# A change to a kernel

A Trainium2 kernel in raw Bass. Each change is traced through the code before it is run; then its result is given, and at the end why.

## The inputs

From the reference program:

~~~python
kernel_name = 'mk_xattn_ffn_d1_seqx_r4_750c02'
~~~

The reference program's inputs, by name, type and shape:

~~~text
x: float32 [16, 128, 512]
ctx_2048: float32 [16, 128, 512]
L0_xattn_w_in: float32 [384, 128]
L0_xattn_b_in: float32 [384]
L0_xattn_w_out: float32 [128, 128]
L0_xattn_b_out: float32 [128]
L0_xattn_w_ct: float32 [128, 128]
L0_xattn_b_ct: float32 [128]
L0_ffn_Wr: float32 [16, 512]
L0_ffn_bias: float32 [16]
L0_ffn_Wg: float32 [16, 512, 256]
L0_ffn_Wu: float32 [16, 512, 256]
L0_ffn_Wd: float32 [16, 256, 512]
L0_ffn_sWg: float32 [512, 256]
L0_ffn_sWu: float32 [512, 256]
L0_ffn_sWd: float32 [256, 512]
~~~

## The kernel

This version passes the check below. Parts that the changes do not touch are left out, as marked.

~~~python
from contextlib import ExitStack
import concourse.bass as bass
from concourse import mybir
F32 = mybir.dt.float32
BF16 = mybir.dt.bfloat16
FR = mybir.dt.float32r
I32 = mybir.dt.int32
ALU = mybir.AluOpType
ACT = mybir.ActivationFunctionType
AX = mybir.AxisListType
P = 128
SEQS, T = 16, 512
HEADS, D = 8, 16
LOCAL = 64
QB = T // P
EPS = 1e-5
EXPERTS, INNER = 16, 256
TOKENS = SEQS * P
GROUP = 64
SUB = P // GROUP
SLOTS = 2 * TOKENS // GROUP + EXPERTS - 1
BLOCKS = -(-SLOTS // SUB)
Q_PARTS = (0, 0, 1, 0, 1, 2)
K_PARTS = (0, 1, 0, 2, 1, 0)
STACK = 6 * D
UNITS = 2 * QB
RING = 4
WD_RING = 3
FIRST_UNIT, LAST_UNIT = -26, UNITS * (SEQS - 1) + 40
DRAIN, DRAINED = UNITS * (SEQS - 1) + 20, 6
SECOND_NORM = -10
MASKED = -1e38
C_ID, C_IOTA, C_REV, C_TILE, C_ONE, C_ROW1, C_SPARE, C_HALF, C_END = 0, 128, 256, 272, 304, 320, 321, 322, 323
B_ID, B_MASK, B_TRI, B_ONES, B_SEL, B_ZERO, B_END = 0, 128, 384, 512, 640, 896, 1152
W_Q, W_K, W_V, W_O, W_CT, W_R, W_BIAS, W_END = 0, 128, 256, 384, 640, 768, 832, 840
BQ, BK, BV0, BV1, BO, BCT, BR = range(W_BIAS, W_BIAS + 7)
TABLE = 5 * BLOCKS
AT_COUNT = SEQS * EXPERTS
AT_TABLE = AT_COUNT + EXPERTS
class Turn:
    def __init__(self, first, trip, step):
        self.first, self.trip, self.step = first, trip, step
        self.n = first if isinstance(trip, int) and trip == 0 else trip * step + first
        self.buf = first % step
        self.round = trip + first // step
    def plus(self, d):
        return Turn(self.first + d, self.trip, self.step)
def after(eng, sem, count):
    if isinstance(count, int) and count <= 0:
        return
    eng.wait_ge(sem, count)
def at(unit, offset):
    n, rest = divmod(unit - offset, UNITS)
    return n if rest == 0 and 0 <= n < SEQS else None
def piece(unit, offset):
    n, j = divmod(unit - offset, UNITS)
    return (n, j) if 0 <= n < SEQS else None
def window(block):
    lo, hi = max(0, P * block - LOCAL), min(T, P * block + P + LOCAL)
    return lo, hi - lo, lo - (P * block - LOCAL)
def xattn_moe_kernel(nc, x, ctx_in, const_f, const_b, w_small, w_gu, w_d, sw_gu, sw_d, out):
    es = ExitStack()
    with es:
        def sb(name, shape, dt=F32):
            return es.enter_context(nc.sbuf_tensor(name, shape, dt))
        def sem(name):
            return es.enter_context(nc.semaphore(name))
        xn_rows = nc.dram_tensor("xn_rows", (TOKENS, T), F32).ap()
        out_rows = out.rearrange("a p t -> (a p) t")
        X = sb("X", [P, SEQS, T])
        swgu = sb("swgu", [P, 4, 512])
# ... lines 72 to 79 left out
        act_in = sb("act_in", [P, 2, INNER])
        y_out = sb("y_out", [P, 2, T])
        used = [0]
        def over(shape, dt=F32):
# ... lines 84 to 96 left out
        qstack = [over([HEADS, T], BF16) for _ in range(RING)]
        kstack = [over([HEADS, T], BF16) for _ in range(RING)]
        vaug = [over([QB, HEADS, 32]) for _ in range(3)]
        enc = [over([T]) for _ in range(2)]
        xn1 = [over([T]) for _ in range(3)]
        qparts = over([3, T], BF16)
        kparts = over([3, T], BF16)
        qres = over([T])
        kres = over([T])
        cb_f = wgu[:, used[0]:used[0] + B_END]
        probs = [over([4, 2 * P]) for _ in range(4)]
        ounorm = [over([T]) for _ in range(2)]
        onorm = [over([T]) for _ in range(2)]
        dens = over([HEADS * T // P])
        recips = over([HEADS * T // P])
        recip_res = over([HEADS * T // P])
        recip_parts = over([3, HEADS * T // P], BF16)
        recip_rows = over([T], BF16)
        gated = over([T])
        rowmaxes = [over([HEADS, QB]) for _ in range(2)]
        mres = over([HEADS * QB])
        mparts = over([3, HEADS * QB], BF16)
        mrows = over([P], BF16)
        wsm = over([W_END])
        beff = over([1])
        stats = over([2, 6])
        moments = over([2, 2])
        rstd = over([2])
        shift = over([2])
        epsd = over([2])
        xn2 = sb("xn2", [P, T])
        xn2T = sb("xn2T", [P, 4, P])
        ones_f = sb("ones_f", [EXPERTS, P])
        warm = sb("warm", [EXPERTS, 1])
        bias_diag = sb("bias_diag", [EXPERTS, EXPERTS])
        bias_rows = sb("bias_rows", [P, EXPERTS])
        top = sb("top", [P, 2, SEQS])
        pick = sb("pick", [P, 2, SEQS])
        hot = sb("hot", [P, 2, SEQS, EXPERTS], BF16)
        tmp = sb("tmp", [P, SEQS, EXPERTS])
        member = sb("member", [P, SEQS, EXPERTS], BF16)
        count = sb("count", [P, 4, EXPERTS])
        count_i = sb("count_i", [P, EXPERTS], I32)
        small = sb("small", [P, 6, SEQS * 2])
        small_i = sb("small_i", [P, 2, SEQS * 2], I32)
        gate_parts = sb("gate_parts", [P, 3, SEQS * 2], BF16)
        gate_res = sb("gate_res", [P, SEQS * 2])
        expert_of = sb("expert_of", [P, BLOCKS * SUB])
        expert_i = sb("expert_i", [P, BLOCKS * SUB], I32)
        slot = sb("slot", [P, 4, BLOCKS])
        gather_i = sb("gather_i", [P, BLOCKS], I32)
        scatter_i = sb("scatter_i", [P, BLOCKS], I32)
        scatter_1 = sb("scatter_1", [GROUP, BLOCKS], I32)
        order = sb("order", [P, BLOCKS * SUB])
        order_i = sb("order_i", [P, BLOCKS * SUB], I32)
        place_i = sb("place_i", [P, BLOCKS * SUB], I32)
        need_i = sb("need_i", [P, BLOCKS * SUB], I32)
        last_i = sb("last_i", [P, EXPERTS], I32)
        gate_of = sb("gate_of", [P, BLOCKS])
        vals = sb("vals", [P, 2 * SEQS, 5])
        wd = X[:, 0:2 * WD_RING, :].rearrange("p a n -> p (a n)")
        wd_half = X[:, 6:8, :], swd
        gu_half = X[:, 8:16, :].rearrange("p (a c) n -> p a (c n)", a=2)
        scratch = X[:, 0:4, :].rearrange("p a t -> p (a t)")
        hot_row = scratch[:, 0:512].bitcast(BF16).rearrange("p (q r) -> p q r", q=8)
        hot_col = scratch[:, 512:512 + 4 * TABLE].bitcast(BF16).rearrange("p (q g b) -> p q g b", q=8, g=5)
        before = X[:, 4:7, :].rearrange("p a t -> p (a t)")[:, 0:SLOTS * EXPERTS].rearrange("p (b e) -> p b e", b=SLOTS)
        table = scratch[:, 1500:1500 + TABLE]
        hot_block = scratch[:, 1750:1750 + 4 * BLOCKS].bitcast(BF16).rearrange("p (q b) -> p q b", q=8)
        bank = [es.enter_context(nc.psum_tensor(f"bank{i}", [P, 512], F32)) for i in range(8)]
        s1, s2, oacc, misc = bank[0:2], bank[2:4], bank[4:6], bank[6:8]
        consts_in, bands_in, weights_in, shared_in = (
            sem(s) for s in ("consts_in", "bands_in", "weights_in", "shared_in"))
        x_in = [sem(f"x_in{i}") for i in range(3)]
        enc_in = [sem(f"enc_in{i}") for i in range(2)]
        q_in = [sem(f"q_in{i}") for i in range(RING)]
        k_in = [sem(f"k_in{i}") for i in range(RING)]
        max_in = [sem(f"max_in{i}") for i in range(RING)]
        xn_stored = [sem(f"xn_stored{i}") for i in range(3)]
        experts_in = sem("experts_in")
        rows_in = [sem(f"rows_in{i}") for i in range(3)]
        wd_in, wd_copied = sem("wd_in"), sem("wd_copied")
        y_stored = [sem(f"y_stored{i}") for i in range(2)]
        gathered = [sem(f"gathered{i}") for i in range(3)]
        added = [sem(f"added{i}") for i in range(2)]
        spare_stored = sem("spare_stored")
        scatter_moved = sem("scatter_moved")
        setup = sem("setup")
        ones_set, ones_in = sem("ones_set"), sem("ones_in")
        beff_mm, beff_ready = sem("beff_mm"), sem("beff_ready")
        diag_ready, bias_mm, bias_ready = sem("diag_ready"), sem("bias_mm"), sem("bias_ready")
        stats1, mom1, eps1, rstd1, shift1, xn1_ready = (
            sem(s) for s in ("stats1", "mom1", "eps1", "rstd1", "shift1", "xn1_ready"))
        stats2, mom2, eps2, rstd2, shift2, xn2_ready = (
            sem(s) for s in ("stats2", "mom2", "eps2", "rstd2", "shift2", "xn2_ready"))
        q_mm, k_mm, v_mm = sem("q_mm"), sem("k_mm"), sem("v_mm")
        q_p1, q_res, q_p2, q_p3 = sem("q_p1"), sem("q_res"), sem("q_p2"), sem("q_p3")
        k_p1, k_res, k_p2, k_p3 = sem("k_p1"), sem("k_res"), sem("k_p2"), sem("k_p3")
        v_ready = sem("v_ready")
        s1_ready, rowmax = sem("s1_ready"), sem("rowmax")
        m_step, m_mm, m_rows = sem("m_step"), sem("m_mm"), sem("m_rows")
        s2_ready, exp_ready, pv_done = sem("s2_ready"), sem("exp_ready"), sem("pv_done")
        o_copied = [sem(f"o_copied{i}") for i in range(2)]
        dens_in = [sem(f"dens_in{i}") for i in range(3)]
        recips_in = [sem(f"recips_in{i}") for i in range(3)]
        den_mm, recip_step, o_ready = sem("den_mm"), sem("recip_step"), sem("o_ready")
        cut_ready = sem("cut_ready")
        proj_mm, relu_ready, gated_ready = sem("proj_mm"), sem("relu_ready"), sem("gated_ready")
        ct_mm, x2_ready = sem("ct_mm"), sem("x2_ready")
        xt_mm, xt_ready, l_mm, l_ready = (sem(s) for s in ("xt_mm", "xt_ready", "l_mm", "l_ready"))
        t_mm, t_ready, gu_mm, silu_ready, act_ready, at_mm, at_ready, dn_mm, y_ready = (
            sem(s) for s in ("t_mm", "t_ready", "gu_mm", "silu_ready", "act_ready", "at_mm", "at_ready",
                             "dn_mm", "y_ready"))
        route, shifted, exp_done = sem("route"), sem("shifted"), sem("exp_done")
        half_ready, last_half = sem("half_ready"), sem("last_half")
        member_ready, rank_mm, hot_blocks, hot_ready, table_mm, tables_ready = (
            sem(s) for s in ("member_ready", "rank_mm", "hot_blocks", "hot_ready", "table_mm", "tables_ready"))
        ident = cf[:, C_ID:C_ID + P]
        identb = cb[:, B_ID:B_ID + P]
        def mask(blk):
            lo, w, off = window(blk)
            return cb[:, B_MASK + off:B_MASK + off + w]
        STACK_DMAS = 6 * 16
        DVE, PE, POOL, SP, SCALAR = (sem(f"passed_{e}") for e in ("dve", "pe", "pool", "sp", "scalar"))
        def stand(eng, own, sem, count):
            after(eng, sem, count)
            if not isinstance(count, int):
                eng.sem_inc(own, 1)
        block = es.enter_context(nc.Block())
        @block.sync
        def _(sp):
            def load_x(n):
                sp.dma_start(X[:, n, :], x[n]).then_inc(x_in[n % 3], 16)
            load_x(0)
            sp.dma_start(cf[:], const_f).then_inc(consts_in, 16)
            sp.dma_start(wsm, w_small).then_inc(weights_in, 16)
            load_x(1)
            sp.dma_start(cb_f, const_b).then_inc(bands_in, 16)
            def send_q(n, groups):
                for g in groups:
                    sp.dma_start(qstack[n % RING][g:STACK:STACK // D, :, :],
                                 qparts[:, Q_PARTS[g], :]).then_inc(q_in[n % RING], 16)
            def send_k(n, groups):
                for g in groups:
                    sp.dma_start(kstack[n % RING][g:STACK:STACK // D, :, :],
                                 kparts[:, K_PARTS[g], :]).then_inc(k_in[n % RING], 16)
            def denominators(n, g):
                sp.wait_ge(o_copied[g], n + 1)
                sp.dma_start(dens[64 * g:64 * g + 64, :], ounorm[g][D:P:32, :]).then_inc(dens_in[n % 3], 16)
            def load_expert(e):
                sp.dma_start(wgu[:, e * 2048:(e + 1) * 2048], w_gu[:, e, :]).then_inc(experts_in, 16)
            def step(U):
                if (n := at(U, 21)) is not None:
                    denominators(n, 0)
                    denominators(n, 1)
                if (n := at(U, 24)) is not None:
                    sp.wait_ge(recip_step, 5 * (n + 1))
                    for p in range(3):
                        sp.dma_start(recip_rows[HEADS * p:HEADS * p + HEADS, :],
                                     recip_parts[:, p, :]).then_inc(recips_in[n % 3], 16)
                if (n := at(U, 9)) is not None:
                    sp.wait_ge(m_rows, n + 1)
                    sp.dma_start(qstack[n % RING][STACK:STACK + 3, :, :], mrows[0:96, :]).then_inc(max_in[n % RING], 16)
                if (n := at(U, -11)) is not None:
                    after(sp, s2_ready, 2 * UNITS * (n - RING + 1))
                    sp.wait_ge(q_p1, n + 1)
                    send_q(n, (0,))
                if (n := at(U, 37)) is not None:
                    sp.wait_ge(xn2_ready, n + 1)
                    sp.dma_start(xn_rows[P * n:P * n + P, :], xn2[:]).then_inc(xn_stored[n % 3], 16)
                if (n := at(U, -10)) is not None:
                    send_q(n, (1, 3))
                if (n := at(U, -9)) is not None:
                    sp.wait_ge(q_p2, n + 1)
                    send_q(n, (2, 4))
                if (n := at(U, -7)) is not None:
                    sp.wait_ge(q_p3, n + 1)
                    send_q(n, (5,))
                    sp.wait_ge(k_p1, n + 1)
                    send_k(n, (0,))
                if (n := at(U, 25)) is not None:
                    after(sp, gated_ready, n - 1)
                    sp.dma_start(enc[n % 2], ctx_in[n]).then_inc(enc_in[n % 2], 16)
                if (n := at(U, -6)) is not None:
                    send_k(n, (2, 5))
                    sp.wait_ge(k_p2, n + 1)
                    send_k(n, (1,))
                if (n := at(U, -5)) is not None:
                    send_k(n, (4,))
                    sp.wait_ge(k_p3, n + 1)
                    send_k(n, (3,))
                if (n := at(U, -33)) is not None and n >= 2:
                    load_x(n)
                for c in range(4):
                    if U == UNITS * (2 + c) + 6:
                        sp.dma_start(swgu[:, c, :], sw_gu[:, c, :]).then_inc(shared_in, 16)
                for c in range(2):
                    if U == UNITS * (6 + c) + 6:
                        sp.dma_start(swd[:, c, :], sw_d[:, c, :]).then_inc(shared_in, 16)
                for k, unit in enumerate((25, 27, 30, 33)):
                    if at(U, unit) == SEQS - 1:
                        sp.wait_ge(s2_ready, 2 * UNITS * SEQS)
                        load_expert(2 * k)
                        load_expert(2 * k + 1)
            for U in range(FIRST_UNIT, LAST_UNIT + 1):
                step(U)
            sp.wait_ge(l_ready, SEQS)
            for b in range(3):
                sp.wait_ge(xn_stored[b], 16 * len(range(b, SEQS, 3)))
            for e in range(2 * RING, EXPERTS):
                sp.wait_ge(silu_ready, e - 2 * RING + 1)
                load_expert(e)
            sp.wait_ge(tables_ready, 1)
            sp.dma_start(scatter_1[:], scatter_i[GROUP:P, :]).then_inc(scatter_moved, 16)
            sp.wait_ge(y_ready, SEQS // 2)
            for e in range(EXPERTS):
                if e >= WD_RING:
                    done = sp.value_load(last_i[0:1, e - WD_RING:e - WD_RING + 1], min_val=SEQS, max_val=SEQS + BLOCKS)
                    stand(sp, SP, dn_mm, done)
                sp.dma_start(wd[:, e % WD_RING * 1024:(e % WD_RING + 1) * 1024], w_d[e]).then_inc(wd_in, 16)
                sp.wait_ge(wd_in, 16 * (e + 1))
        @block.gpsimd
        def _(pool):
            v = nc.gpsimd
            def inverse_deviation(which, n, mom, eps, out_sem):
                pool.wait_ge(mom, n + 1)
                v.tensor_scalar(epsd[:, which:which + 1], moments[:, which, 1:2], EPS, None,
                                ALU.add).then_inc(eps, 1)
                pool.wait_ge(eps, n + 1)
                v.tensor_tensor(rstd[:, which:which + 1], epsd[:, which:which + 1],
                                cf[:, C_HALF:C_HALF + 1], ALU.pow).then_inc(out_sem, 1)
            def mean_shift(which, n, rstd_sem, out_sem):
                pool.wait_ge(rstd_sem, n + 1)
                v.tensor_scalar(shift[:, which:which + 1], moments[:, which, 0:1], rstd[:, which:which + 1],
                                -1.0, ALU.mult, ALU.mult).then_inc(out_sem, 1)
            def third_part(n, res, to, p2_sem, p3_sem):
                pool.wait_ge(p2_sem, n + 1)
                v.tensor_tensor(to[:, 2, :], res, to[:, 1, :], ALU.subtract).then_inc(p3_sem, 1)
            def split_reciprocals(n):
                pool.wait_ge(recip_step, 5 * n + 1)
                v.tensor_copy(recip_parts[:, 0, :], recips).then_inc(recip_step, 1)
                pool.wait_ge(recip_step, 5 * n + 2)
                v.tensor_tensor(recip_res, recips, recip_parts[:, 0, :], ALU.subtract).then_inc(recip_step, 1)
                pool.wait_ge(recip_step, 5 * n + 3)
                v.tensor_copy(recip_parts[:, 1, :], recip_res).then_inc(recip_step, 1)
                pool.wait_ge(recip_step, 5 * n + 4)
                v.tensor_tensor(recip_parts[:, 2, :], recip_res, recip_parts[:, 1, :],
                                ALU.subtract).then_inc(recip_step, 1)
            def split_max(n):
                tops = rowmaxes[n % 2].rearrange("p a b -> p (a b)")
                after(pool, m_mm, n)
                pool.wait_ge(rowmax, 2 * UNITS * (n + 1))
                v.tensor_copy(mparts[:, 0, :], tops).then_inc(m_step, 1)
                pool.wait_ge(m_step, 4 * n + 1)
                v.tensor_tensor(mres, tops, mparts[:, 0, :], ALU.subtract).then_inc(m_step, 1)
                pool.wait_ge(m_step, 4 * n + 2)
                v.tensor_copy(mparts[:, 1, :], mres).then_inc(m_step, 1)
                pool.wait_ge(m_step, 4 * n + 3)
                v.tensor_tensor(mparts[:, 2, :], mres, mparts[:, 1, :], ALU.subtract).then_inc(m_step, 1)
            def cut_band(n, j):
                _, w, off = window(j // 2)
                pool.wait_ge(exp_ready, 2 * UNITS * n + 2 * j + 2)
                before, behind = probs[j % 4][:, :, 0:P - off], probs[j % 4][:, :, P - off:w]
                v.affine_select(out=before, in_=before, compare_op=ALU.is_ge, fill=0.0, base=off,
                                pattern=[[0, 4], [1, P - off]], channel_multiplier=-1)
                v.affine_select(out=behind, in_=behind, compare_op=ALU.is_ge, fill=0.0, base=0,
                                pattern=[[0, 4], [-1, w - P + off]],
                                channel_multiplier=1).then_inc(cut_ready, 1)
            def gate(n):
                pool.wait_ge(relu_ready, n + 1)
                pool.wait_ge(enc_in[n % 2], 16 * (n // 2 + 1))
                v.tensor_tensor(gated, gated, enc[n % 2], ALU.mult).then_inc(gated_ready, 1)
            def step(U):
# ... lines 370 to 385 left out
                if (n := at(U, -7)) is not None:
                    third_part(n, kres, kparts, k_p2, k_p3)
            v.memset(kstack[0][STACK:STACK + 3, :, :], -1.0).then_inc(ones_set, 1)
            pool.wait_ge(ones_set, 1)
            pool.wait_ge(consts_in, 16)
# ... lines 391 to 393 left out
            def gather(j):
                held = (SEQS + j) % 3
                pool.wait_ge(t_mm, SEQS + j - 2)
                nc.gpsimd.indirect_dma_start(
                    rows[:, held, :], None, xn_rows[:, :],
                    bass.IndirectOffsetOnAxis(ap=gather_i[:, j:j + 1], axis=0),
                    bounds_check=TOKENS - 1, oob_is_err=True).then_inc(gathered[held], 16)
            def add_group(j, g):
                seen = pool.value_load(order_i[0:1, SUB * j + g:SUB * j + g + 1], min_val=16, max_val=16 * BLOCKS)
# ... lines 403 to 413 left out
                nc.gpsimd.indirect_dma_start(
                    out_rows[:, :], bass.IndirectOffsetOnAxis(ap=to[0:GROUP, j:j + 1], axis=0),
                    y_out[GROUP * g:GROUP * g + GROUP, j % 2, :], None, bounds_check=TOKENS - 1,
                    oob_is_err=False, compute_op=ALU.add).then_inc(added[j % 2], 16)
            AHEAD = 5
            for j in range(AHEAD):
                gather(j)
            pool.wait_ge(spare_stored, 16)
            for b in range(2):
                pool.wait_ge(y_stored[b], 16 * (SEQS // 2))
# ... lines 424 to 432 left out
        def _(pe):
# ... lines 434 to 436 left out
            def fold_biases():
                for g in range(2):
                    last = mm(oacc[0][:, 0:1], wsm[:, W_O + P * g:W_O + P * g + P], wsm[:, BV0 + g:BV0 + g + 1],
                              start=(g == 0), stop=(g == 1))
                last.then_inc(beff_mm, 1)
                pe.wait_ge(setup, 4)
                pe.wait_ge(diag_ready, 1)
                mm(oacc[1][:, 0:EXPERTS], ones_f[:], bias_diag[:], start=True, stop=True).then_inc(bias_mm, 1)
            def scores(n, j, half):
                blk, hg = j // 2, j % 2
                lo, w, _ = window(blk)
                if j == 0 and half == 0:
                    pe.wait_ge(q_in[n % RING], STACK_DMAS * (n // RING + 1))
                    pe.wait_ge(k_in[n % RING], STACK_DMAS * (n // RING + 1))
                after(pe, rowmax, 2 * UNITS * n + 2 * j + half - 1)
                for i in range(2):
                    h = 4 * hg + 2 * half + i
                    last = mm(s1[half][:, 256 * i:256 * i + w],
                              qstack[n % RING][0:STACK, h, P * blk:P * blk + P],
                              kstack[n % RING][0:STACK, h, lo:lo + w], start=True, stop=True)
                last.then_inc(s1_ready, 1)
            def shifted_scores(n, j, half):
                blk, hg = j // 2, j % 2
                lo, w, _ = window(blk)
                if j == 0 and half == 0:
                    if n == 0:
                        pe.wait_ge(ones_set, 1)
# ... lines 464 to 467 left out
                for i in range(2):
                    h = 4 * hg + 2 * half + i
                    last = mm(s2[half][:, 256 * i:256 * i + w],
                              kstack[n % RING][0:STACK + 3, h, P * blk:P * blk + P],
                              qstack[n % RING][0:STACK + 3, h, lo:lo + w], start=True, stop=True)
                last.then_inc(s2_ready, 1)
            def attend_values(n, j):
# ... lines 475 to 477 left out
                if j == 0:
                    pe.wait_ge(v_ready, n + 1)
                if n == 0 and j == 0:
                    pe.wait_ge(beff_ready, 1)
                    pe.wait_ge(bias_ready, 1)
# ... lines 483 to 489 left out
            def project_q(n):
                pe.wait_ge(xn1_ready, n + 1)
                if n >= 5:
                    pe.wait_ge(o_ready, 2 * (n - 5) + 1)
                else:
                    after(pe, v_ready, n - 1)
                    after(pe, q_res, n)
                mm(misc[0][:], wsm[:, W_Q:W_Q + P], xn1[n % 3], start=True, stop=True).then_inc(q_mm, 1)
            def project_k(n):
                if n >= 5:
                    pe.wait_ge(relu_ready, n - 4)
                else:
                    after(pe, m_rows, n - 2)
                    after(pe, k_res, n)
                mm(misc[1][:], wsm[:, W_K:W_K + P], xn1[n % 3], start=True, stop=True).then_inc(k_mm, 1)
            def project_v(n):
                after(pe, x2_ready, n - 3)
                pe.wait_ge(q_res, min(n + 2, SEQS))
                for k in range(QB):
                    last = mm(misc[0][:, P * k:P * k + P], xn1[n % 3][:, P * k:P * k + P], wsm[:, W_V:W_V + P],
                              start=True, stop=True)
                last.then_inc(v_mm, 1)
            def turn_max(n):
                if n == 0:
                    pe.wait_ge(setup, 6)
                pe.wait_ge(m_step, 4 * (n + 1))
                pe.wait_ge(k_res, min(n + 3, SEQS))
                after(pe, relu_ready, n - 2)
                nc.tensor.transpose(misc[1][:].bitcast(BF16)[0:96, 0:P],
                                    mparts.rearrange("p a b -> p (a b)"), identb).then_inc(m_mm, 1)
            def spread_reciprocals(n):
                pe.wait_ge(recips_in[n % 3], 48 * (n // 3 + 1))
                pe.wait_ge(v_ready, min(n + 4, SEQS))
                after(pe, x2_ready, n)
                pe.wait_ge(m_rows, min(n + 3, SEQS))
                after(pe, relu_ready, n)
                for g in range(2):
                    mm(misc[g][:], cb[0:3 * HEADS, B_SEL + P * g:B_SEL + P * g + P], recip_rows[0:3 * HEADS, :],
                       start=True, stop=True).then_inc(den_mm, 1)
            def project_out(n, g):
                pe.wait_ge(o_ready, 2 * n + 2)
                last = mm(misc[1][:], wsm[:, W_O + P * g:W_O + P * g + P], onorm[g], start=(g == 0), stop=(g == 1))
                if g == 1:
                    last.then_inc(proj_mm, 1)
            def mix_channels(n):
                pe.wait_ge(gated_ready, n + 1)
                after(pe, l_ready, n)
                pe.wait_ge(q_res, min(n + 6, SEQS))
                mm(misc[0][:], wsm[:, W_CT:W_CT + P], gated, start=True, stop=True).then_inc(ct_mm, 1)
            def turn_xn2(n):
                pe.wait_ge(xn2_ready, n + 1)
                pe.wait_ge(q_res, min(n + 7, SEQS))
                pe.wait_ge(o_ready, min(2 * n + 3, 2 * SEQS))
                for k in range(4):
                    last = nc.tensor.transpose(misc[0][:, P * k:P * k + P], xn2[:, P * k:P * k + P], ident)
                last.then_inc(xt_mm, 1)
            def router(n):
                pe.wait_ge(xt_ready, n + 1)
                for k in range(4):
                    last = mm(misc[0][:, 0:EXPERTS], xn2T[:, k, :], wsm[:, W_R + 16 * k:W_R + 16 * k + 16],
                              start=(k == 0), stop=(k == 3))
                last.then_inc(l_mm, 1)
            def step(U):
# ... lines 553 to 557 left out
                if p := piece(U, -1):
                    scores(*p, 1)
                if (p := piece(U, 14)) and p[1] % 2 == 0:
                    attend_values(p[0], p[1])
                    attend_values(p[0], p[1] + 1)
# ... lines 563 to 607 left out
            def half_gate_up(k, half):
                pe.wait_ge(t_ready, k.n + 1)
                after(pe, act_ready, k.n - 1)
                for c in (2 * half, 2 * half + 1):
                    last = mm(gb[k.buf][:], rowsT[:, k.buf, c, :], swgu[:, c, :], start=(c == 0), stop=(c == 3))
                if half == 1:
                    last.then_inc(gu_mm, 1)
# ... lines 615 to 625 left out
            def gate_up(k, between=None):
                pe.wait_ge(t_ready, k.n + 1)
                after(pe, act_ready, k.n - 1)
                for c in range(4):
                    last = mm(gb[k.buf][:], rowsT[:, k.buf, c, :], swgu[:, c, :], start=(c == 0), stop=(c == 3))
                    if c == 2 and between:
                        turn_act(between)
                last.then_inc(gu_mm, 1)
            def first_expert(k):
                return pe.value_load(expert_i[0:1, bass.ds((k.n - SEQS) * SUB, 1)], min_val=0, max_val=EXPERTS - 1)
# ... lines 636 to 645 left out
            def turn_act(k):
                pe.wait_ge(act_ready, k.n + 1)
                after(pe, at_ready, k.n - 1)
                for c in range(2):
                    o = INNER * k.buf + P * c
                    last = nc.tensor.transpose(ab[:, o:o + P], act_in[:, k.buf, P * c:P * c + P], ident)
                last.then_inc(at_mm, 1)
            def down(k, out_bank=None):
                to = yb[k.buf] if out_bank is None else out_bank
                pe.wait_ge(at_ready, k.n + 1)
                after(pe, y_ready, k.n - 1)
                for c in range(2):
                    last = mm(to[:], actT[:, k.buf, c, :], swd[:, c, :], start=(c == 0), stop=(c == 1))
                last.then_inc(dn_mm, 1)
            def wd_place(k):
                return pe.value_load(place_i[0:1, (k.n - SEQS) * SUB:(k.n - SEQS) * SUB + 1], min_val=0,
                                     max_val=WD_RING - 1)
# ... lines 663 to 684 left out
            def chunk(trip):
                pe.wait_ge(hot_ready, trip + 1)
                for q in range(8):
                    last = mm(rb[:, AT_TABLE:AT_TABLE + TABLE], hot_row[:, q, :], hot_col[:, q, :, :].rearrange("p g b -> p (g b)"),
                              start=(trip == 0 and q == 0), stop=(trip == 3 and q == 7))
                last.then_inc(table_mm, 1)
            for U in range(FIRST_UNIT, LAST_UNIT + 1):
                step(U)
            pe.wait_ge(l_ready, SEQS)
            def pe_step(k):
                gate_up(k, k.plus(-1))
                turn_rows(k.plus(1), not (isinstance(k.n, int) and k.n == SEQS - 1))
                down(k.plus(-1))
            def routed_step(k, expert, place):
# ... lines 699 to 733 left out
        def _(act):
            act.wait_ge(setup, 4)
            nc.scalar.activation(warm[:], ones_f[:, 0:1], ACT.Identity)
            act.wait_ge(consts_in, 16)
            def copy_ones():
                act.wait_ge(ones_set, 1)
                for b in range(1, RING):
                    act.dma_start(kstack[b][STACK:STACK + 3, :, :],
                                  kstack[0][STACK:STACK + 3, :, :]).then_inc(ones_in, 16)
            def biases_out():
                act.wait_ge(beff_mm, 1)
                nc.scalar.activation(beff, oacc[0][:, 0:1], ACT.Identity, bias=wsm[:, BO:BO + 1]).then_inc(beff_ready, 1)
                act.wait_ge(bias_mm, 1)
                nc.scalar.copy(bias_rows[:], oacc[1][:, 0:EXPERTS]).then_inc(bias_ready, 1)
            def normalise1(n):
                act.wait_ge(shift1, n + 1)
                after(act, v_mm, n - 2)
                nc.scalar.activation(xn1[n % 3], X[:, n, :], ACT.Identity, bias=shift[:, 0:1],
                                     scale=rstd[:, 0:1]).then_inc(xn1_ready, 1)
            def normalise2(n):
                act.wait_ge(shift2, n + 1)
                if n >= 1:
                    act.wait_ge(xn_stored[(n - 1) % 3], 16 * ((n - 1) // 3 + 1))
                after(act, xt_mm, n)
                nc.scalar.activation(xn2[:], X[:, n, :], ACT.Identity, bias=shift[:, 1:2],
                                     scale=rstd[:, 1:2]).then_inc(xn2_ready, 1)
            def first_q(n):
                act.wait_ge(q_mm, n + 1)
                if n >= 1:
                    act.wait_ge(q_in[(n - 1) % RING], STACK_DMAS * ((n - 1) // RING + 1))
                nc.scalar.activation(qparts[:, 0, :], misc[0][:], ACT.Identity, bias=wsm[:, BQ:BQ + 1]).then_inc(q_p1, 1)
            def second_q(n):
                act.wait_ge(q_res, n + 1)
                nc.scalar.copy(qparts[:, 1, :], qres).then_inc(q_p2, 1)
            def first_k(n):
                act.wait_ge(k_mm, n + 1)
                if n >= 1:
                    act.wait_ge(k_in[(n - 1) % RING], STACK_DMAS * ((n - 1) // RING + 1))
                nc.scalar.activation(kparts[:, 0, :], misc[1][:], ACT.Identity, bias=wsm[:, BK:BK + 1]).then_inc(k_p1, 1)
            def second_k(n):
                act.wait_ge(k_res, n + 1)
                nc.scalar.copy(kparts[:, 1, :], kres).then_inc(k_p2, 1)
            def values_out(n):
                act.wait_ge(v_mm, n + 1)
                after(act, pv_done, UNITS * (n - 2))
                nc.scalar.copy(vaug[n % 3][:, :, :, 0:D].rearrange("p b h d -> p (b h) d"),
                               misc[0][:].rearrange("p (g d) -> p g d", d=D)).then_inc(v_ready, 1)
            def exponentials(n, j):
                _, w, _ = window(j // 2)
                after(act, pv_done, UNITS * n + j - 3)
                for half in range(2):
                    act.wait_ge(s2_ready, 2 * UNITS * n + 2 * j + half + 1)
                    nc.scalar.activation(
                        probs[j % 4][:, 2 * half:2 * half + 2, 0:w],
                        s2[half][:].rearrange("p (j c) -> p j c", j=2)[:, :, 0:w],
                        ACT.Exp, scale=D ** -0.5).then_inc(exp_ready, 1)
            def copy_out(n, hg):
                act.wait_ge(pv_done, UNITS * n + UNITS - 1 + hg)
                after(act, o_ready, 2 * n)
                nc.scalar.copy(ounorm[hg], oacc[hg][:]).then_inc(o_copied[hg], 1)
            def rectify(n):
                act.wait_ge(proj_mm, n + 1)
                after(act, ct_mm, n)
                nc.scalar.activation(gated, misc[1][:], ACT.Relu, bias=beff).then_inc(relu_ready, 1)
            def xn2_out(n):
                act.wait_ge(xt_mm, n + 1)
                after(act, l_mm, n)
                nc.scalar.copy(xn2T[:].rearrange("p a b -> p (a b)"), misc[0][:]).then_inc(xt_ready, 1)
            def step(U):
                if (n := at(U, 30)) is not None:
                    rectify(n)
                if (n := at(U, 39)) is not None:
                    xn2_out(n)
                if (n := at(U, -12)) is not None:
                    first_q(n)
                if (n := at(U, 36)) is not None:
                    normalise2(n)
                if (n := at(U, -11)) is not None:
                    second_q(n)
                if (n := at(U, -8)) is not None:
                    first_k(n)
                if (n := at(U, -7)) is not None:
                    second_k(n)
                    if n == 0:
                        biases_out()
                        copy_ones()
                        act.dma_start(out_rows[TOKENS:TOKENS + P, :], y_out[:, 1, :]).then_inc(spare_stored, 16)
                if (n := at(U, 2)) is not None:
                    values_out(n)
                n = 1 if U == SECOND_NORM else at(U, -21)
                if n is not None and (n != 1 or U == SECOND_NORM):
                    normalise1(n)
                    if n == 0:
                        act.wait_ge(weights_in, 16)
                        nc.scalar.activation(bias_diag[:], cf[0:EXPERTS, C_ID:C_ID + EXPERTS], ACT.Copy,
                                             scale=wsm[0:EXPERTS, BR:BR + 1]).then_inc(diag_ready, 1)
                if (n := at(U, 21)) is not None:
                    copy_out(n, 0)
                    copy_out(n, 1)
                if p := piece(U, 11):
                    exponentials(*p)
                if U == DRAIN - 4:
                    for k in range(3):
                        act.wait_ge(xn_stored[k], 16)
                        load_rows(Turn(k, 0, 2))
                drain_shared(U - DRAIN)
            def drain_shared(i):
                b, rest = divmod(i - 2, 3)
                if rest == 0 and 0 < b < DRAINED:
                    act_copy(Turn(b - 1, 0, 2))
                if rest == 0 and 0 <= b < DRAINED:
                    silu(Turn(b, 0, 2))
                if i == 0:
                    rows_copy(Turn(0, 0, 2))
                if rest == 0 and 0 <= b < DRAINED:
                    rows_copy(Turn(b + 1, 0, 2))
                b, rest = divmod(i + 9, 3)
                if rest == 0 and 3 <= b <= DRAINED + 2:
                    act.wait_ge(xn_stored[b % 3], 16 * (b // 3 + 1))
                    load_rows(Turn(b, 0, 2))
                b, rest = divmod(i - 7, 3)
                if rest == 0 and 0 <= b < DRAINED - 1:
                    store_shared(Turn(b, 0, 2))
            tb, gb, ab, yb = bank[0:2], bank[2:4], bank[4], bank[5:7]
            act.wait_ge(setup, 5)
            def load_rows(k):
                after(act, t_mm, k.n - 2)
                act.dma_start(rows[:, k.n % 3, :], xn_rows[bass.ds(k.n * P, P), :]).then_inc(rows_in[k.n % 3], 16)
            def rows_copy(k):
                act.wait_ge(t_mm, k.n + 1)
                after(act, gu_mm, k.n - 1)
                nc.scalar.copy(rowsT[:, k.buf, :, :].rearrange("p a b -> p (a b)"),
                               tb[k.buf][:]).then_inc(t_ready, 1)
            def act_copy(k):
                act.wait_ge(at_mm, k.n + 1)
                after(act, dn_mm, k.n - 1)
                nc.scalar.copy(actT[:, k.buf, :, :].rearrange("p a b -> p (a b)"),
                               ab[:, INNER * k.buf:INNER * k.buf + INNER]).then_inc(at_ready, 1)
            def result(k, first=None):
                j = k.n - SEQS
                rows_of = slice(0, P if first is None else GROUP)
                act.wait_ge(dn_mm, k.n + 1)
                if j < 2:
                    act.wait_ge(y_stored[j], 16 * (SEQS // 2))
                else:
                    act.wait_ge(added[j % 2], 32 * (j // 2))
                nc.scalar.activation(y_out[rows_of, k.buf, :], yb[k.buf][rows_of, :], ACT.Copy,
                                     scale=gate_of[rows_of, j:j + 1]).then_inc(y_ready, 1)
            def silu(k):
                act.wait_ge(gu_mm, k.n + 1)
                after(act, at_mm, k.n - 1)
                nc.scalar.activation(act_in[:, k.buf, :], gb[k.buf][:, 0:INNER], ACT.Silu).then_inc(silu_ready, 1)
            def store_shared(k):
                act.wait_ge(y_ready, k.n + 1)
                act.dma_start(out_rows[bass.ds(k.n * P, P), :], y_out[:, k.buf, :]).then_inc(y_stored[k.buf], 16)
            for U in range(FIRST_UNIT, LAST_UNIT + 1):
                step(U)
            act.wait_ge(shifted, 1)
            nc.scalar.activation(logits[:], logits[:], ACT.Exp).then_inc(exp_done, 1)
            def step_experts(k, load, store):
                act_copy(k.plus(-1))
                rows_copy(k.plus(1))
                if load:
                    load_rows(k.plus(3))
                silu(k)
                if store:
                    store_shared(k.plus(-1))
            for b in range(3):
                act.wait_ge(xn_stored[b], 16 * len(range(b, SEQS - 1, 3)))
            for k in range(DRAINED, SEQS - 4):
                step_experts(Turn(k, 0, 2), True, True)
            act.wait_ge(xn_stored[(SEQS - 1) % 3], 16 * len(range((SEQS - 1) % 3, SEQS, 3)))
            step_experts(Turn(SEQS - 4, 0, 2), True, True)
            for k in range(SEQS - 3, SEQS - 1):
                step_experts(Turn(k, 0, 2), False, True)
            def step_routed(k):
                silu(k)
                if k.n == SEQS:
                    store_shared(k.plus(-1))
                else:
                    result(k.plus(-1))
                act_copy(k)
                if k.n + 2 < SEQS + BLOCKS:
                    rows_copy(k.plus(2))
                if k.n + 1 < SEQS + BLOCKS:
                    wd_copy(k.plus(1))
            def wd_copy(k):
                j = k.n - SEQS
                place = act.value_load(place_i[0:1, j * SUB + 1:j * SUB + 2], min_val=0, max_val=WD_RING - 1)
                need = act.value_load(need_i[0:1, j * SUB + 1:j * SUB + 2], min_val=16, max_val=16 * EXPERTS)
                if j == 0:
                    act.wait_ge(y_ready, SEQS // 2)
                else:
                    act.wait_ge(dn_mm, k.n - 1)
                stand(act, SCALAR, wd_in, need)
                nc.scalar.copy(wd_half[k.buf].rearrange("p a n -> p (a n)"),
                               wd[:, bass.ds(place * 1024, 1024)]).then_inc(wd_copied, 1)
            act_copy(Turn(14, 0, 2))
            rows_copy(Turn(SEQS, 0, 2))
            silu(Turn(15, 0, 2))
            store_shared(Turn(14, 0, 2))
            act_copy(Turn(15, 0, 2))
            rows_copy(Turn(SEQS + 1, 0, 2))
            act.wait_ge(tables_ready, 1)
            wd_copy(Turn(SEQS, 0, 2))
            for k in range(BLOCKS):
                step_routed(Turn(SEQS + k, 0, 2))
            result(Turn(SEQS + BLOCKS - 1, 0, 2), 0)
        @block.vector
        def _(dve):
            v = nc.vector
            for b in range(3):
                v.memset(vaug[b][:, :, :, D:2 * D], 1.0).then_inc(setup, 1)
            v.memset(ones_f[:], 1.0).then_inc(setup, 1)
            v.memset(y_out[:, 1, :], 0.0).then_inc(setup, 1)
            def seq(n):
                return X[:, bass.ds(n, 1), :].rearrange("p a t -> p (a t)")
            def moments_of(which, n, st, mom):
                v.bn_stats(stats[:, which, :], seq(n)).then_inc(st, 1)
                dve.wait_ge(st, n + 1)
                v.bn_aggr(moments[:, which, :], stats[:, which, :]).then_inc(mom, 1)
            def first_moments(n):
                dve.wait_ge(x_in[n % 3], 16 * (n // 3 + 1))
                after(dve, xn1_ready, n)
                moments_of(0, n, stats1, mom1)
            def residue_q(n):
                dve.wait_ge(q_p1, n + 1)
                after(dve, q_p3, n)
                v.scalar_tensor_tensor(qres, misc[0][:], wsm[:, BQ:BQ + 1], qparts[:, 0, :],
                                       ALU.add, ALU.subtract).then_inc(q_res, 1)
            def residue_k(n):
                dve.wait_ge(k_p1, n + 1)
                after(dve, k_p3, n)
                v.scalar_tensor_tensor(kres, misc[1][:], wsm[:, BK:BK + 1], kparts[:, 0, :],
                                       ALU.add, ALU.subtract).then_inc(k_res, 1)
            def maximum(n, j, half):
                blk, hg = j // 2, j % 2
                _, w, off = window(blk)
                h = 4 * hg + 2 * half
                if j == 0 and half == 0:
                    after(dve, m_step, 4 * (n - 2) + 2)
                dve.wait_ge(s1_ready, 2 * UNITS * n + 2 * j + half + 1)
                for i in range(2):
                    o = s1[half][:, 256 * i:256 * i + w]
                    last = v.tensor_tensor_reduce(o, o, cb[:, B_MASK + off:B_MASK + off + w], 1.0, MASKED * 2.0,
                                                  ALU.add, ALU.max, rowmaxes[n % 2][:, h + i, blk:blk + 1])
                last.then_inc(rowmax, 1)
            def max_rows(n):
                dve.wait_ge(m_mm, n + 1)
                if n >= 1:
                    dve.wait_ge(max_in[(n - 1) % RING], 16 * ((n - 1) // RING + 1))
                v.tensor_copy(mrows[0:96, :], misc[1][:].bitcast(BF16)[0:96, 0:P]).then_inc(m_rows, 1)
            def reciprocals(n):
                dve.wait_ge(dens_in[n % 3], 32 * (n // 3 + 1))
                if n >= 1:
                    dve.wait_ge(recips_in[(n - 1) % 3], 48 * ((n - 1) // 3 + 1))
                v.reciprocal(recips, dens).then_inc(recip_step, 1)
            def normalise_out(n, g):
                after(dve, proj_mm, n)
                dve.wait_ge(den_mm, 2 * n + g + 1)
                v.tensor_tensor(onorm[g], ounorm[g], misc[g][:], ALU.mult).then_inc(o_ready, 1)
            def add_attention(n):
                dve.wait_ge(ct_mm, n + 1)
                v.scalar_tensor_tensor(seq(n), misc[0][:], wsm[:, BCT:BCT + 1], seq(n),
                                       ALU.add, ALU.add).then_inc(x2_ready, 1)
            def second_moments(n):
                dve.wait_ge(x2_ready, n + 1)
                after(dve, xn2_ready, n)
                moments_of(1, n, stats2, mom2)
            def logits_out(n):
                dve.wait_ge(l_mm, n + 1)
                dve.wait_ge(bias_ready, 1)
                v.tensor_tensor(logits[:, n, :], misc[0][:, 0:EXPERTS], bias_rows[:],
                                ALU.add).then_inc(l_ready, 1)
            def step(U):
                if (n := at(U, 33)) is not None:
                    add_attention(n)
                if (n := at(U, 9)) is not None:
                    max_rows(n)
                if (n := at(U, 27)) is not None:
                    normalise_out(n, 0)
                if p := piece(U, -1):
                    maximum(*p, 0)
                if (n := at(U, 40)) is not None:
                    logits_out(n)
                if (n := at(U, -8)) is not None:
                    residue_k(n)
                if (n := at(U, 34)) is not None:
                    second_moments(n)
# ... lines 1023 to 1033 left out
            def drain_shared(i):
                b, rest = divmod(i - 2, 3)
                if rest == 0 and 0 <= b < DRAINED:
                    activate(Turn(b, 0, 2))
                b, rest = divmod(i - 6, 3)
                if rest == 0 and 0 <= b < DRAINED - 1:
                    if b == 1:
                        dve.wait_ge(spare_stored, 16)
                    result(Turn(b, 0, 2), yb[0])
            tb, gb, ab, yb, rb = bank[0:2], bank[2:4], bank[4], bank[5:7], bank[7]
            linked = [0]
            def link(ins):
                linked[0] += 1
                ins.then_inc(route, 1)
                dve.wait_ge(route, linked[0])
            def each(ap):
                return ap.unsqueeze(2).to_broadcast([P, SEQS, EXPERTS])
            def flat(ap):
                return ap.rearrange("p a b -> p (a b)")
            def rev():
                return cf[:, C_REV:C_REV + EXPERTS].unsqueeze(1).to_broadcast([P, SEQS, EXPERTS])
            def softmax():
                dve.wait_ge(l_ready, SEQS)
                link(v.tensor_reduce(pick[:, 0, :], logits[:], AX.X, ALU.max))
                v.tensor_tensor(logits[:], logits[:], each(pick[:, 0, :]), ALU.subtract).then_inc(shifted, 1)
                dve.wait_ge(exp_done, 1)
                link(v.tensor_reduce(pick[:, 0, :], logits[:], AX.X, ALU.add))
                link(v.reciprocal(pick[:, 1, :], pick[:, 0, :]))
                link(v.tensor_tensor(logits[:], logits[:], each(pick[:, 1, :]), ALU.mult))
            def choice(k):
                link(v.tensor_reduce(top[:, k, :], logits[:], AX.X, ALU.max))
                link(v.tensor_tensor(tmp[:], logits[:], each(top[:, k, :]), ALU.is_equal))
                link(v.tensor_tensor(tmp[:], tmp[:], rev(), ALU.mult))
                link(v.tensor_reduce(pick[:, k, :], tmp[:], AX.X, ALU.max))
                link(v.tensor_tensor(hot[:, k, :, :], rev(), each(pick[:, k, :]), ALU.is_equal))
            def without_first():
                link(v.scalar_tensor_tensor(flat(logits[:]), flat(hot[:, 0, :, :]), -2.0,
                                            flat(logits[:]), ALU.mult, ALU.add))
            def members():
                v.tensor_tensor(member[:], hot[:, 0, :, :], hot[:, 1, :, :], ALU.add).then_inc(member_ready, 1)
            def copy_ranks_and_counts():
                dve.wait_ge(rank_mm, 1)
                v.tensor_copy(count[:, 0, :], rb[:, AT_COUNT:AT_TABLE])
                link(v.tensor_copy(flat(tmp[:]), rb[:, 0:AT_COUNT]))
# ... lines 1078 to 1101 left out
            def slots():
                for k in range(2):
                    link(v.tensor_tensor(logits[:], hot[:, k, :, :], tmp[:], ALU.mult))
                    link(v.tensor_reduce(small[:, 0, SEQS * k:SEQS * (k + 1)], logits[:], AX.X, ALU.add))
                link(v.tensor_copy(small_i[:, 0, :], small[:, 0, :]))
                link(v.tensor_scalar(small_i[:, 1, :], small_i[:, 0, :], 7, None, ALU.arith_shift_right))
                link(v.tensor_scalar(small_i[:, 0, :], small_i[:, 0, :], P - 1, None, ALU.bitwise_and))
                v.tensor_copy(small[:, 1, :], small_i[:, 1, :])
                link(v.tensor_copy(small[:, 2, :], small_i[:, 0, :]))
# ... lines 1111 to 1168 left out
            def activate(k):
                dve.wait_ge(silu_ready, k.n + 1)
                v.tensor_tensor(act_in[:, k.buf, :], act_in[:, k.buf, :], gb[k.buf][:, INNER:2 * INNER],
                                ALU.mult).then_inc(act_ready, 1)
            def result(k, from_bank=None):
                bank_of = yb[k.buf] if from_bank is None else from_bank
                dve.wait_ge(dn_mm, k.n + 1)
                after(dve, y_stored[k.buf], 16 * k.round)
                v.tensor_tensor(y_out[:, k.buf, :], bank_of[:], seq(k.n), ALU.add).then_inc(y_ready, 1)
            def copy_half(k):
                e = dve.value_load(expert_i[0:1, bass.ds((k.n - SEQS) * SUB + 1, 1)], min_val=0, max_val=EXPERTS - 1)
                if k.n >= SEQS + 2:
                    dve.wait_ge(gu_mm, k.n - 1)
                else:
                    dve.wait_ge(experts_in, 16 * EXPERTS)
                v.tensor_copy(gu_half[:, k.buf, :], wgu[:, bass.ds(e * 2048, 2048)]).then_inc(half_ready, 1)
            def step_experts(k):
                activate(k)
                result(k.plus(-1))
# ... lines 1188 to 1243 left out
            dve.wait_ge(added[(BLOCKS - 1) % 2], 32 * ((BLOCKS - 1) // 2))
            v.tensor_scalar(y_out[GROUP:P, last % 2, :], yb[last % 2][GROUP:P, :],
                            gate_of[GROUP:P, BLOCKS - 1:BLOCKS], None, ALU.mult).then_inc(last_half, 1)
def constants():
# ... lines 1248 to 1255 left out
    f[:, C_ROW1] = np.arange(P) + 1
    f[:, C_SPARE] = np.arange(P) + TOKENS + 1
    f[:, C_HALF] = -0.5
    b = np.zeros((P, B_END), np.float32)
# ... lines 1260 to 1267 left out
def kernel(**inputs):
# ... lines 1269 to 1300 left out
    args = [nc.dram_tensor(k, v.shape, mybir.dt.from_np(v.dtype), kind="ExternalInput").ap()
            for k, v in arrays.items()]
    out = nc.dram_tensor("out", (SEQS + 1, P, T), F32, kind="ExternalOutput").ap()
# ... lines 1304 to 1307 left out
~~~

## The check

Each version is built for the chip and then run in the instruction-level simulator with its race detector on. The run must end, and the outputs must be finite and agree with the reference within bounds. A version can fail by a data race, a semaphore race, a deadlock, NaN or inf, wrong values, a read of memory that it has not written, or a refusal by the build. The simulator fills memory that was never written with NaN and refuses most reads of bytes that still belong to an earlier tile.

## Change 1, to the kernel above

~~~diff
--- before.py
+++ after.py
@@ -167,7 +167,7 @@
         s1, s2, oacc, misc = bank[0:2], bank[2:4], bank[4:6], bank[6:8]
         consts_in, bands_in, weights_in, shared_in = (
             sem(s) for s in ("consts_in", "bands_in", "weights_in", "shared_in"))
-        x_in = [sem(f"x_in{i}") for i in range(3)]
+        x_in = [sem(f"x_in{i}") for i in range(4)]
         enc_in = [sem(f"enc_in{i}") for i in range(2)]
         q_in = [sem(f"q_in{i}") for i in range(RING)]
         k_in = [sem(f"k_in{i}") for i in range(RING)]
@@ -226,12 +226,14 @@
         @block.sync
         def _(sp):
             def load_x(n):
-                sp.dma_start(X[:, n, :], x[n]).then_inc(x_in[n % 3], 16)
+                sp.dma_start(X[:, n, :], x[n]).then_inc(x_in[n % 4], 16)
             load_x(0)
             sp.dma_start(cf[:], const_f).then_inc(consts_in, 16)
             sp.dma_start(wsm, w_small).then_inc(weights_in, 16)
             load_x(1)
             sp.dma_start(cb_f, const_b).then_inc(bands_in, 16)
+            load_x(2)
+            load_x(3)
             def send_q(n, groups):
                 for g in groups:
                     sp.dma_start(qstack[n % RING][g:STACK:STACK // D, :, :],
@@ -279,13 +281,15 @@
                     sp.dma_start(enc[n % 2], ctx_in[n]).then_inc(enc_in[n % 2], 16)
                 if (n := at(U, -6)) is not None:
                     send_k(n, (2, 5))
-                    sp.wait_ge(k_p2, n + 1)
-                    send_k(n, (1,))
+                    if n > 0:
+                        sp.wait_ge(k_p2, n + 1)
+                        send_k(n, (1,))
                 if (n := at(U, -5)) is not None:
-                    send_k(n, (4,))
+                    if n > 0:
+                        send_k(n, (4,))
                     sp.wait_ge(k_p3, n + 1)
                     send_k(n, (3,))
-                if (n := at(U, -33)) is not None and n >= 2:
+                if (n := at(U, -33)) is not None and n >= 4:
                     load_x(n)
                 for c in range(4):
                     if U == UNITS * (2 + c) + 6:
@@ -815,9 +819,15 @@
                 if (n := at(U, -7)) is not None:
                     second_k(n)
                     if n == 0:
+                        act.wait_ge(k_p2, 1)
+                        for g in (1, 4):
+                            act.dma_start(kstack[0][g:STACK:STACK // D, :, :],
+                                          kparts[:, K_PARTS[g], :]).then_inc(k_in[0], 16)
                         biases_out()
-                        copy_ones()
-                        act.dma_start(out_rows[TOKENS:TOKENS + P, :], y_out[:, 1, :]).then_inc(spare_stored, 16)
+                if U == 1:
+                    copy_ones()
+                if U == 3:
+                    act.dma_start(out_rows[TOKENS:TOKENS + P, :], y_out[:, 1, :]).then_inc(spare_stored, 16)
                 if (n := at(U, 2)) is not None:
                     values_out(n)
                 n = 1 if U == SECOND_NORM else at(U, -21)
@@ -953,7 +963,7 @@
                 dve.wait_ge(st, n + 1)
                 v.bn_aggr(moments[:, which, :], stats[:, which, :]).then_inc(mom, 1)
             def first_moments(n):
-                dve.wait_ge(x_in[n % 3], 16 * (n // 3 + 1))
+                dve.wait_ge(x_in[n % 4], 16 * (n // 4 + 1))
                 after(dve, xn1_ready, n)
                 moments_of(0, n, stats1, mom1)
             def residue_q(n):
~~~

### Trace

1. The hunks, in order.
- `x_in` grows from three semaphores to four.
- `load_x` increments `x_in[n % 4]`. `load_x(2)` and `load_x(3)` move to the SP prologue, after the `cb_f` load, and write X[:, 2] and X[:, 3].
- At unit -6, SP skips `wait_ge(k_p2, 1)` and group 1 for n = 0. At unit -5 it skips group 4 for n = 0. The stepped `load_x` now starts at n = 4.
- On the Activation queue at unit -7, n = 0: a wait on `k_p2`, then groups 1 and 4 of `kstack[0]`, incrementing `k_in[0]`. `copy_ones()` moves to U == 1 and the spare-row store to U == 3.
- `first_moments` waits on `x_in[n % 4]` for 16 * (n // 4 + 1).

2. x_in counts. n = 0, 1, 2, 3 wait for 16 on semaphores 0, 1, 2, 3. n = 4 waits for 32 on semaphore 0, and n = 15 waits for 64 on semaphore 3. Each semaphore receives four loads (0, 4, 8, 12 on semaphore 0), so the final value 64 is reached. Every load is still issued once: 0 to 3 in the prologue, and 4 to 15 at U = 8n - 33, that is -1 to 87, all inside FIRST_UNIT = -26 and LAST_UNIT = 160.

3. Can two loads that share an x_in be in flight together? The Trainium skill's DMA page warns that a count can then be met by the later DMA's early engines. Load 4 is issued at U = -1. By then SP has run unit -11 and unit -3, with `sp.wait_ge(q_p1, n + 1)` for n = 0 and 1. `q_p1` follows `q_mm`, which follows `xn1_ready`, `shift1`, `rstd1` and `mom1`, and `mom1` comes after DVE's wait on `x_in`. So load 0 has landed and its wait has passed. In general load n at 8n - 33 follows SP's wait on q_p1 >= n - 3 at unit 8(n - 4) - 11 = 8n - 43. For n = 15 those are units 87 and 77. Closed by the `q_p1` wait.

4. Do the early writes of X[:, 2] and X[:, 3] hit other users? X has sixteen separate rows of T. Its aliases `wd`, `scratch`, `before`, `wd_half` and `gu_half` serve the routing and expert phases, after all sequences. The printed first reader of row 2 is `moments_of(0, 2, ...)` behind x_in[2] >= 16, and `normalise1(2)` follows `shift1`. No write precedes the loads. Closed.

5. Who fills groups 1 and 4 of kstack[0]? K_PARTS[1] = K_PARTS[4] = 1, so the source is kparts[:, 1, :], written by `nc.scalar.copy(kparts[:, 1, :], kres).then_inc(k_p2, 1)` on the same engine. Issue order alone would not make that write visible to a DMA, but `act.wait_ge(k_p2, 1)` stands between, on an increment attached to the copy. The copy needs only `k_res` >= 1, so the wait is met. The destination AP `[g:STACK:STACK // D]` is partitions g, 6+g, ..., 90+g, stepped in dim 0 alone, and SP uses the same form. SP and Activation are both HWDGE, with no cast involved. Legal.

6. k_in[0] totals. For n = 0, SP issues groups 0, 2, 5, 3, which is 4 * 16 = 64, and Activation adds 2 * 16 = 32, making 96 = STACK_DMAS. Can 96 be met with one DMA missing? Every DMA gives exactly 16 and there are six, so 96 needs all six, whichever queue they ran on. Could an n = 4 increment join? SP's `after(sp, s2_ready, 2 * UNITS * (n - RING + 1))` at n = 4 needs 16 shifted scores, which PE issues after `scores(0, 0, 0)` waited on k_in[0] >= 96. `first_k(1)` also waits for 96 before `k_p1` reaches 2. So n = 4's six come after both waits, and 192 again needs all of them. No different set of increments can satisfy the wait.

7. Are kparts and kstack overwritten too early? `first_k(1)` waits k_in[0] >= 96 before writing part 0. `second_k(1)` writes part 1 behind k_res >= 2, which needs k_p1 >= 2, hence after that wait. Pool's `third_part(1)` writes part 2 behind k_p2 >= 2. The two queues write disjoint partitions of kstack[0], and Pool's memset covers 96 to 98 only. Closed by the wait in `first_k`.

8. The dropped SP wait on k_p2 >= 1: what else leaned on it? The remaining n = 0 sends are groups 0, 2 and 5 (part 0, behind k_p1 >= 1, waited at unit -7) and group 3 (part 2, behind `sp.wait_ge(k_p3, n + 1)`). Pool produces k_p3 after its own wait on k_p2. For n >= 1 the wait and both groups remain. Nothing loses its order.

9. Does copy_ones at U == 1 arrive too late? It writes kstack[1..3] partitions 96 to 98 from kstack[0], behind `ones_set`. `scores` reads 0:STACK, so it does not touch them. `shifted_scores` does read them, and its lines 464 to 467, where a wait on `ones_in` would stand, are left out. The printed n = 0 branch waits on `ones_set`, and kstack[0] gets its ones from the memset. kstack[1]'s partitions 96 to 98 are first read by shifted scores of sequence 1, a full UNITS = 8 after sequence 0's. Those feed `exponentials` at unit 11 for n = 0 and unit 19 for n = 1, so even a wait by n = 0 would fall after U = 1 on the schedule.
Could a cycle form? Before `copy_ones()` at U == 1 Activation waits for first_q(1), second_q(1), first_k(1), second_k(1) and normalisations. These depend on projections, k_in[0], residues and moments. PE's projections wait on `v_ready` or `m_rows` only with counts that are non-positive at n <= 1. None of them requires `shifted_scores`. Activation reaches U == 1.

10. The spare store at U == 3. y_out[:, 1, :] was zeroed, and `act.wait_ge(setup, 5)` precedes the unit loop. The first overwriting result, b = 1 in DVE's `drain_shared`, has `dve.wait_ge(spare_stored, 16)`, and it runs from DRAIN = 140 on. Pool's scatter waits for the same count. Between -7 and 3 nothing printed writes y_out. At U = 2 Activation runs `values_out(0)`, whose `v_mm` waits only for q_res >= 2, so U == 3 is reached too.

11. SP's later progress. Activation's new instructions at unit -7 precede `biases_out`, whose `beff_mm` and `bias_mm` come from PE independently of groups 1 and 4. PE's `scores(0)` needs k_in[0] = 96, and both shares are issued without needing scores. One more semaphore brings the printed list to about 126, below the 256 on the core, of which some are reserved. No SBUF or PSUM is added.

12. Weighing. The riskiest new access is the Activation-issued read of kparts part 1 into kstack[0] on a semaphore that SP also increments. `act.wait_ge(k_p2, 1)` closes the read, and the exact total of 96 closes the count. The reuse of x_in is held by `q_p1`. The remaining uncertainty is the hidden `ones_in` wait, whose timing has ample slack. The forecast is that the version passes.

Verdict before the run: it passes the check (chance of passing: 90 in 100).

### Result

The version passed the check. It also gave the right result on a Trainium2 chip.

## Why change 1 passed

A near version failed with a semaphore race:

~~~text
SemaphoreRace: DVE (I-12741) waits for semaphore $104 x_in0 >= 16, which can be met by SP (I-52) (incremented it to 16) and also by SP (I-58) (incremented it to 32): on hardware the wait may pass after either.
~~~

From that version to this one:

~~~diff
--- before.py
+++ after.py
@@ -168,5 +168,5 @@
         consts_in, bands_in, weights_in, shared_in = (
             sem(s) for s in ("consts_in", "bands_in", "weights_in", "shared_in"))
-        x_in = [sem(f"x_in{i}") for i in range(3)]
+        x_in = [sem(f"x_in{i}") for i in range(4)]
         enc_in = [sem(f"enc_in{i}") for i in range(2)]
         q_in = [sem(f"q_in{i}") for i in range(RING)]
@@ -227,5 +227,5 @@
         def _(sp):
             def load_x(n):
-                sp.dma_start(X[:, n, :], x[n]).then_inc(x_in[n % 3], 16)
+                sp.dma_start(X[:, n, :], x[n]).then_inc(x_in[n % 4], 16)
             load_x(0)
             sp.dma_start(cf[:], const_f).then_inc(consts_in, 16)
@@ -964,5 +964,5 @@
                 v.bn_aggr(moments[:, which, :], stats[:, which, :]).then_inc(mom, 1)
             def first_moments(n):
-                dve.wait_ge(x_in[n % 3], 16 * (n // 3 + 1))
+                dve.wait_ge(x_in[n % 4], 16 * (n // 4 + 1))
                 after(dve, xn1_ready, n)
                 moments_of(0, n, stats1, mom1)
~~~

The place most likely to break is the prologue. With `load_x(2)` and `load_x(3)` moved there, nothing in SP's stream holds loads 0 to 3 apart, so all four can be in flight before DVE's first wait. `x_in[n % 4]`, with four semaphores and `16 * (n // 4 + 1)`, gives each its own count.

The near version kept `n % 3`, so loads 0 and 3 both incremented `x_in0`. Its message says DVE's wait for 16 can be met by I-52 or by I-58. I-52 to I-58 are seven ids, and the prologue issues seven DMAs, so I-58 is likely `load_x(3)`. The rule is in the message and in the Trainium skill's DMA page: two DMAs in flight on one semaphore can fill each other's count.

Before the change, modulo 3 was safe: load 3 was issued at unit 8 * 3 - 33 = -9, after SP's `sp.wait_ge(q_p1, n + 1)` at unit -11, which follows DVE's wait on load 0. Modulo 4 keeps this for later reuse: load 4 at unit -1 follows that same wait.

The other shared count also holds: `k_in[0]` gets 64 from SP and 32 from Activation, exactly `STACK_DMAS` = 96. The version gave the right result on the chip; no chip run of the near version is shown.

The trace in hindsight. Steps 2 and 3 decided it: separate semaphores for loads 0 to 3, then reuse held by `q_p1`. Step 3 did not spell out that modulo 3 would pair loads 0 and 3, though its question covers it. Recounted: units -1 and 87, 64 + 32 = 96, and 126 semaphores all hold. Step 9's `ones_in` timing, step 11's place for the bias matmuls, step 6's PE order and step 3's calls of the Pool helpers rest on left-out lines. The pass settles, for this version, that the moved `copy_ones()` makes no deadlock and that no race is reported.

To carry over. When DMA loads are hoisted so that more are in flight at once, check that no two of them share a semaphore unless each wait on it counts both, or the later one's increment is ordered after the wait that does not count it or after the increments that this wait counts.
